# Attention phase of the fused layer: split of the first group's rotary sine product between GpSimd and VectorE, and new order of value projections, flat transposes and exponentials

A Trainium2 kernel in raw Bass, reviewed for correctness before it was run.

## The reference

~~~python
import numpy as np
import jax
import jax.numpy as jnp
def _softmax(x, axis=-1):
    return jax.nn.softmax(x, axis=axis)
def _gelu(x):
    return jax.nn.gelu(x, approximate=True)
def _silu(x):
    return jax.nn.silu(x)
def _sigmoid(x):
    return jax.nn.sigmoid(x)
def _layernorm(x, axis=-1, eps=1e-05):
    m = jnp.mean(x, axis=axis, keepdims=True)
    v = jnp.var(x, axis=axis, keepdims=True)
    return (x - m) / jnp.sqrt(v + eps)
def _scatter_add(tgt, idx, src, axis=0):
    return tgt.at[idx].add(src)
def _segment_sum(src, seg, n):
    return jax.ops.segment_sum(src, seg, n)
kernel_name = 'mk_early_fusion_d1_tok_img1024_r4_4831ce'
def setup_inputs(seed: int=0):
    np.random.seed(seed)
    _w = jnp.asarray
    def _rec_inputs():
        import jax
        import jax.numpy as jnp
        _rk = jax.random.key(seed)
        x = -0.00016672 + 0.999947 * jax.random.normal(jax.random.fold_in(_rk, 1), (16, 3, 96, 96), jnp.float32)
        txt = 0.434251 + 1.14597 * jax.random.normal(jax.random.fold_in(_rk, 2), (16, 32, 256), jnp.float32)
        return (x, txt)
    x, txt = _rec_inputs()
    def _L0_tok_setup():
        import jax, jax.numpy as jnp
        import numpy as np
        DIM = 256
        IMG = 96
        P = 16
        C = 3
        TEMP = 10000.0
        EPS = 1e-05
        PATCH_DIM = C * P * P
        HP = IMG // P
        def layernorm(x, gamma, beta):
            mu = jnp.mean(x, axis=-1, keepdims=True)
            var = jnp.var(x, axis=-1, keepdims=True)
            return (x - mu) * jax.lax.rsqrt(var + EPS) * gamma + beta
        def posemb_sincos_2d(h, w, dim, dtype):
            y, x = jnp.meshgrid(jnp.arange(h), jnp.arange(w), indexing='ij')
            omega = jnp.arange(dim // 4, dtype=jnp.float32) / (dim // 4 - 1)
            omega = 1.0 / TEMP ** omega
            y = y.reshape(-1)[:, None] * omega[None, :]
            x = x.reshape(-1)[:, None] * omega[None, :]
            pe = jnp.concatenate((jnp.sin(x), jnp.cos(x), jnp.sin(y), jnp.cos(y)), axis=1)
            return pe.astype(dtype)
        key = jax.random.key(seed)
        ks = jax.random.split(key, 8)
        B = 64
        img = jax.random.normal(ks[0], (B, C, IMG, IMG), dtype=jnp.float32)
        cls_token = jax.random.normal(ks[1], (1, 1, DIM), dtype=jnp.float32)
        cls_pos_embedding = jax.random.normal(ks[2], (1, 1, DIM), dtype=jnp.float32)
        ln1_g = jnp.ones((PATCH_DIM,), jnp.float32)
        ln1_b = jnp.zeros((PATCH_DIM,), jnp.float32)
        W = jax.random.normal(ks[3], (PATCH_DIM, DIM), dtype=jnp.float32) / np.sqrt(PATCH_DIM)
        bias = jnp.zeros((DIM,), jnp.float32)
        ln2_g = jnp.ones((DIM,), jnp.float32)
        ln2_b = jnp.zeros((DIM,), jnp.float32)
        return {'img': img, 'cls_token': cls_token, 'cls_pos_embedding': cls_pos_embedding, 'ln1_g': ln1_g, 'ln1_b': ln1_b, 'W': W, 'bias': bias, 'ln2_g': ln2_g, 'ln2_b': ln2_b}
    _L0_tok_all = _L0_tok_setup()
    _L0_tok_in = {k: v for k, v in _L0_tok_all.items() if k in ('cls_token', 'cls_pos_embedding', 'ln1_g', 'ln1_b', 'W', 'bias', 'ln2_g', 'ln2_b')}
    del _L0_tok_all
    def _L0_attn_setup():
        import jax, jax.numpy as jnp
        import numpy as np
        B, M, D = (8, 512, 256)
        def _rope_tables(m, d):
            i = jnp.arange(d // 2, dtype=jnp.float32)
            theta = jnp.power(jnp.float32(10000.0), -2.0 * (i - 1.0) / d)
            ang = jnp.arange(m, dtype=jnp.float32)[:, None] * theta[None, :]
            return (jnp.cos(ang), jnp.sin(ang))
        def _rotate(t, cos, sin):
            te, to = (t[..., 0::2], t[..., 1::2])
            re = te * cos + to * sin
            ro = -te * sin + to * cos
            return jnp.stack([re, ro], axis=-1).reshape(t.shape)
        key = jax.random.key(seed)
        kx, kq, kk, kv = jax.random.split(key, 4)
        x = jax.random.normal(kx, (B, M, D), dtype=jnp.float32)
        wq = jax.random.normal(kq, (D, D), dtype=jnp.float32) * 0.02
        wk = jax.random.normal(kk, (D, D), dtype=jnp.float32) * 0.02
        wv = jax.random.normal(kv, (D, D), dtype=jnp.float32) * 0.02
        return {'x': x, 'wq': wq, 'wk': wk, 'wv': wv}
    _L0_attn_all = _L0_attn_setup()
    _L0_attn_in = {k: v for k, v in _L0_attn_all.items() if k in ('wq', 'wk', 'wv')}
    del _L0_attn_all
    def _L0_ffn_setup():
        import jax, jax.numpy as jnp
        import numpy as np
        H, F, E_SHARED, E_ROUTED, K = (256, 1024, 1, 8, 2)
        def _expert(x, w_up, w_down):
            h = jax.nn.gelu(jnp.einsum('bsh,hf->bsf', x, w_up), approximate=False)
            return jnp.einsum('bsf,fh->bsh', h, w_down)
        key = jax.random.key(seed)
        ks = jax.random.split(key, 6)
        x = jax.random.normal(ks[0], (4, 512, H), dtype=jnp.float32)
        s = 0.02
        shared_up = jax.random.normal(ks[1], (E_SHARED, H, F), dtype=jnp.float32) * s
        shared_down = jax.random.normal(ks[2], (E_SHARED, F, H), dtype=jnp.float32) * s
        routed_up = jax.random.normal(ks[3], (E_ROUTED, H, F), dtype=jnp.float32) * s
        routed_down = jax.random.normal(ks[4], (E_ROUTED, F, H), dtype=jnp.float32) * s
        router_w = jax.random.normal(ks[5], (H, E_ROUTED), dtype=jnp.float32) * s
        return {'x': x, 'shared_up': shared_up, 'shared_down': shared_down, 'routed_up': routed_up, 'routed_down': routed_down, 'router_w': router_w}
    _L0_ffn_all = _L0_ffn_setup()
    _L0_ffn_in = {k: v for k, v in _L0_ffn_all.items() if k in ('shared_up', 'shared_down', 'routed_up', 'routed_down', 'router_w')}
    del _L0_ffn_all
    return {'x': x, 'txt': txt, 'L0_tok_cls_token': _L0_tok_in['cls_token'], 'L0_tok_cls_pos_embedding': _L0_tok_in['cls_pos_embedding'], 'L0_tok_ln1_g': _L0_tok_in['ln1_g'], 'L0_tok_ln1_b': _L0_tok_in['ln1_b'], 'L0_tok_W': _L0_tok_in['W'], 'L0_tok_bias': _L0_tok_in['bias'], 'L0_tok_ln2_g': _L0_tok_in['ln2_g'], 'L0_tok_ln2_b': _L0_tok_in['ln2_b'], 'L0_attn_wq': _L0_attn_in['wq'], 'L0_attn_wk': _L0_attn_in['wk'], 'L0_attn_wv': _L0_attn_in['wv'], 'L0_ffn_shared_up': _L0_ffn_in['shared_up'], 'L0_ffn_shared_down': _L0_ffn_in['shared_down'], 'L0_ffn_routed_up': _L0_ffn_in['routed_up'], 'L0_ffn_routed_down': _L0_ffn_in['routed_down'], 'L0_ffn_router_w': _L0_ffn_in['router_w']}
def reference(x, txt, L0_tok_cls_token, L0_tok_cls_pos_embedding, L0_tok_ln1_g, L0_tok_ln1_b, L0_tok_W, L0_tok_bias, L0_tok_ln2_g, L0_tok_ln2_b, L0_attn_wq, L0_attn_wk, L0_attn_wv, L0_ffn_shared_up, L0_ffn_shared_down, L0_ffn_routed_up, L0_ffn_routed_down, L0_ffn_router_w):
    import jax
    import jax.numpy as jnp
    def _L0_tok_ref(img, cls_token, cls_pos_embedding, ln1_g, ln1_b, W, bias, ln2_g, ln2_b):
        import jax, jax.numpy as jnp
        import numpy as np
        DIM = 256
        IMG = 96
        P = 16
        C = 3
        TEMP = 10000.0
        EPS = 1e-05
        PATCH_DIM = C * P * P
        HP = IMG // P
        def layernorm(x, gamma, beta):
            mu = jnp.mean(x, axis=-1, keepdims=True)
            var = jnp.var(x, axis=-1, keepdims=True)
            return (x - mu) * jax.lax.rsqrt(var + EPS) * gamma + beta
        def posemb_sincos_2d(h, w, dim, dtype):
            y, x = jnp.meshgrid(jnp.arange(h), jnp.arange(w), indexing='ij')
            omega = jnp.arange(dim // 4, dtype=jnp.float32) / (dim // 4 - 1)
            omega = 1.0 / TEMP ** omega
            y = y.reshape(-1)[:, None] * omega[None, :]
            x = x.reshape(-1)[:, None] * omega[None, :]
            pe = jnp.concatenate((jnp.sin(x), jnp.cos(x), jnp.sin(y), jnp.cos(y)), axis=1)
            return pe.astype(dtype)
        b = img.shape[0]
        x = img.reshape(b, C, HP, P, HP, P)
        x = jnp.transpose(x, (0, 2, 4, 3, 5, 1))
        x = x.reshape(b, HP, HP, PATCH_DIM)
        x = layernorm(x, ln1_g, ln1_b)
        x = jnp.einsum('bhwp,pd->bhwd', x, W) + bias
        x = layernorm(x, ln2_g, ln2_b)
        pe = posemb_sincos_2d(HP, HP, DIM, x.dtype)
        x = x.reshape(b, HP * HP, DIM) + pe[None]
        cls_tokens = jnp.broadcast_to(cls_token + cls_pos_embedding, (b, 1, DIM))
        return jnp.concatenate((cls_tokens, x), axis=1)
    def _L0_attn_ref(x, wq, wk, wv):
        import jax, jax.numpy as jnp
        import numpy as np
        B, M, D = (8, 512, 256)
        def _rope_tables(m, d):
            i = jnp.arange(d // 2, dtype=jnp.float32)
            theta = jnp.power(jnp.float32(10000.0), -2.0 * (i - 1.0) / d)
            ang = jnp.arange(m, dtype=jnp.float32)[:, None] * theta[None, :]
            return (jnp.cos(ang), jnp.sin(ang))
        def _rotate(t, cos, sin):
            te, to = (t[..., 0::2], t[..., 1::2])
            re = te * cos + to * sin
            ro = -te * sin + to * cos
            return jnp.stack([re, ro], axis=-1).reshape(t.shape)
        b, m, d = x.shape
        q = x @ wq.T
        k = x @ wk.T
        v = x @ wv.T
        cos, sin = _rope_tables(m, d)
        qr = _rotate(q, cos, sin)
        kr = _rotate(k, cos, sin)
        scale = 1.0 / jnp.sqrt(jnp.float32(d))
        scores = jnp.einsum('bqd,bkd->bqk', qr, kr) * scale
        attn = jax.nn.softmax(scores, axis=-1)
        return jnp.einsum('bqk,bkd->bqd', attn, v)
    def _L0_ffn_ref(x, shared_up, shared_down, routed_up, routed_down, router_w):
        import jax, jax.numpy as jnp
        import numpy as np
        H, F, E_SHARED, E_ROUTED, K = (256, 1024, 1, 8, 2)
        def _expert(x, w_up, w_down):
            h = jax.nn.gelu(jnp.einsum('bsh,hf->bsf', x, w_up), approximate=False)
            return jnp.einsum('bsf,fh->bsh', h, w_down)
        shared_out = jnp.zeros_like(x)
        for i in range(E_SHARED):
            shared_out = shared_out + _expert(x, shared_up[i], shared_down[i])
        probs = jax.nn.softmax(jnp.einsum('bsh,he->bse', x, router_w), axis=-1)
        top_k_prob, top_k_idx = jax.lax.top_k(probs, K)
        onehot = jax.nn.one_hot(top_k_idx, E_ROUTED, dtype=x.dtype)
        gates = jnp.einsum('bsk,bske->bse', top_k_prob, onehot)
        routed_out = jnp.zeros_like(x)
        for e in range(E_ROUTED):
            y = _expert(x, routed_up[e], routed_down[e])
            routed_out = routed_out + gates[..., e:e + 1] * y
        return shared_out + routed_out + x
    h = _L0_tok_ref(x, L0_tok_cls_token, L0_tok_cls_pos_embedding, L0_tok_ln1_g, L0_tok_ln1_b, L0_tok_W, L0_tok_bias, L0_tok_ln2_g, L0_tok_ln2_b)
    h = jnp.concatenate([h, txt], axis=1)
    h = h + _L0_attn_ref(_layernorm(h, axis=-1), L0_attn_wq, L0_attn_wk, L0_attn_wv)
    h = h + _L0_ffn_ref(_layernorm(h, axis=-1), L0_ffn_shared_up, L0_ffn_shared_down, L0_ffn_routed_up, L0_ffn_routed_down, L0_ffn_router_w)
    return h
_drawn_inputs = setup_inputs
def setup_inputs(seed=0):
    import zlib
    import numpy as np
    out = dict(_drawn_inputs(seed))
    spreads = {'L0_tok_ln1_g': (1.0, 0.2),
     'L0_tok_ln1_b': (0.0, 0.1),
     'L0_tok_bias': (0.0, 0.1),
     'L0_tok_ln2_g': (1.0, 0.2),
     'L0_tok_ln2_b': (0.0, 0.1)}
    factors = {'L0_attn_wq': 8.0,
     'L0_attn_wk': 8.0,
     'L0_ffn_routed_up': 4.599,
     'L0_ffn_routed_down': 4.481,
     'L0_ffn_router_w': 5.043}
    for name, (base, spread) in spreads.items():
        noise = np.random.default_rng([zlib.crc32(name.encode()), seed]).standard_normal(out[name].shape)
        drawn = base * np.exp(spread * noise) if base else spread * noise
        out[name] = jnp.asarray(drawn.astype(out[name].dtype))
    for name, factor in factors.items():
        out[name] = (out[name] * factor).astype(out[name].dtype)
    return out
~~~

## The kernel before

This version passed the check below.

Parts that the change does not touch are left out, as marked.

~~~python
from contextlib import ExitStack
import concourse.bass as bass
from concourse import mybir
F32 = mybir.dt.float32
F32R = mybir.dt.float32r
I32 = mybir.dt.int32
U32 = mybir.dt.uint32
ALU = mybir.AluOpType
ACT = mybir.ActivationFunctionType
AX = mybir.AxisListType
P = 128
NB, NPATCH, NTXT, D, F, NE = 16, 36, 32, 256, 1024, 8
SEQ = 1 + NPATCH + NTXT
T = NB * SEQ
PATCH = 768
EPS = 1e-5
KD = D // P
KF = F // P
TOK = 96
NTOK = NB * NPATCH // TOK
KP = PATCH // P
GB = 4
NG = NB // GB
GT = GB * SEQ
QSCALE = 1.0 / 16.0
NT = -(-T // P)
TPAD = NT * P
ROWS = [min(P, T - P * i) for i in range(NT)]
NBUF_FLAT = 3
LAG = 3
SG = 3
NSG = NT // SG
SN = SG * P
TILES = (2 * T - NE) // P + NE
XW = D + 5
C_TOK, C_EXP, C_GATE = D, D + 1, D + 3
CAP = -(-T // P)
RING = 3
EW = 2 * KD * F
UPW = KD * F
NX = NE + 1
S_VALID, S_RANK, S_THR, S_TILE = 0, NT, NT + NE, NT + NE + CAP
S_TOK = S_TILE + TILES
S_ONE = S_TOK + NT + 1
NSMALL = S_ONE + NE
def fusion_layer(nc, patches, txt, cls_token, cls_pos, ln1_gb, tok_w, tok_bias, ln2_g, ln2_b,
# ... lines 47 to 50 left out
    def sb(name, shape, dt=F32, where=ctx, side="left"):
        return where.enter_context(nc.sbuf_tensor(name, shape, dt, side=side))
    def sem(name):
        return ctx.enter_context(nc.semaphore(name))
    img_d = nc.dram_tensor("img_tokens", [NB * NPATCH, D], F32).ap()
    h2_d = nc.dram_tensor("h_after_attention", [T, D], F32).ap()
    slots_d = nc.dram_tensor("slots", [TILES * P, XW], F32).ap()
    with ctx:
# ... lines 59 to 91 left out
        ring0 = early.enter_context(nc.sbuf_tensor("ring0", [P, 2 * EW], F32))
# ... lines 93 to 109 left out
        wv2 = sb("wv2", [P, 2, KD, D], F32R, where=early)
        rope = sb("rope", [P, 2, SEQ], where=early)
        h = sb("h", [SEQ, NB, D], where=early)
        hn = sb("hn", [SEQ, GB, D], where=early)
# ... lines 114 to 117 left out
        hT = sb("hT", [P, 2, 2, KD, GT], F32R, where=early)
        qks = sb("qks", [P, 2, 2, GT], where=early)
        qsin = sb("qsin", [P, 2, 2, GT], where=early)
        qk = sb("qk", [P, 2, 2, GT], where=early)
        sc = sb("sc", [SEQ, GB, SEQ], where=early)
# ... lines 123 to 137 left out
        ps = ctx.enter_context(nc.psum_tensor("ps", [P, 8, 512], F32))
# ... lines 139 to 152 left out
        a_norm_in, a_low, a_w = sem("a_norm_in"), sem("a_low"), sem("a_w")
        a_qks, a_sin = sem("a_qks"), sem("a_sin")
        a_qk, a_rope, a_v, a_vs = (sem(n) for n in ("a_qk", "a_rope", "a_v", "a_vs"))
        a_scores, a_sub, a_exp, a_pT, a_pTs = (sem(n) for n in ("a_scores", "a_sub", "a_exp", "a_pT", "a_pTs"))
# ... lines 157 to 195 left out
        def _(sp):
# ... lines 197 to 206 left out
            sp.dma_start(wvs[:, :, :], wv.rearrange("(k p) d -> p k d", p=P)).then_inc(attn_w_in, 16)
            sp.dma_start(rope[:, :, :], c_rope).then_inc(rope_in, 16)
            sp.dma_start(small[:, :], c_small).then_inc(consts_in, 16)
            sp.dma_start(rw[:, :, :], router_w.rearrange("(k p) e -> p k e", p=P)).then_inc(router_in, 16)
            sp.wait_ge(cls_ready, 1)
            sp.dma_start(h[0:1, :, :], clsr[0:1, 2:3, :].to_broadcast([1, NB, D])).then_inc(text_in, 16)
            g = 0
            for i in range(NTOK):
                sp.wait_ge(t_done, i + 1)
                sp.dma_start(img_d[TOK * i:TOK * (i + 1), :], tt[:, i % 3, :]).then_inc(img_out[i], 16)
                while g < NG and NPATCH * GB * (g + 1) <= TOK * (i + 1):
                    for j in range(i + 1):
                        sp.wait_ge(img_out[j], 16)
# ... lines 220 to 224 left out
            sp.dma_start(slots_d.rearrange("(t p) w -> p t w", p=P),
                         gact[:, 0:1, 0:XW].to_broadcast([P, TILES, XW])).then_inc(slots_init, 16)
            sp.dma_start(out[T:T + P, :], gact[:, 0, 0:D]).then_inc(slots_init, 16)
            for g in range(NG):
# ... lines 229 to 256 left out
        def _(pool):
# ... lines 258 to 269 left out
            def split(x, part, c0, c1):
                pool.wait_ge(w_in[part], 16 * (x + 1))
                hi, lo = (ring[:, x % RING, v, UPW * part + c0:UPW * part + c1] for v in range(2))
                link(nc.gpsimd.tensor_scalar(hi, stage[:, part, c0:c1], 1.0, 0.0, ALU.mult, ALU.add))
                return nc.gpsimd.tensor_tensor(lo, stage[:, part, c0:c1], hi.bitcast(F32), ALU.subtract)
            def turn_done(x):
                pool.wait_ge(w_free, 2 * x + 2)
                pool.sem_inc(w_ready, 4)
            def prepare_half(x, part):
                if x > RING and part == 0:
                    pool.wait_ge(ffn_done, tiles_before(x - RING) + 1)
                    pool.sem_inc(slot_free, 1)
                elif x == RING and part == 0:
                    pool.wait_ge(ffn_done, 1)
                split(x, part, 0, UPW).then_inc(w_free, 1)
# ... lines 285 to 287 left out
            link(nc.gpsimd.memset(half_neg[:, :], -0.5))
            pool.sem_inc(half_ready, 1)
            nc.gpsimd.memset(hT_n[:, :, :, T:TPAD].bitcast(F32), 0.0).then_inc(pads, 1)
            def root(o, i, n, done):
# ... lines 292 to 295 left out
            for k in range(NTOK + 4):
# ... lines 297 to 299 left out
                if k == 3:
                    pool.wait_ge(tok_vec_in, 48)
                    pool.wait_ge(pe_in, 16)
                    link(nc.gpsimd.tensor_tensor(pe[:, :, :], pe[:, :, :],
                                                 vecs[:, 2:3, :].to_broadcast([TOK, NTOK, D]), ALU.add))
                    pool.wait_ge(cls_in, 32)
                    nc.gpsimd.tensor_tensor(clsr[:, 2, :], clsr[:, 0, :], clsr[:, 1, :], ALU.add).then_inc(cls_ready, 1)
                if k == NTOK + 3:
                    attention_root(1)
                i = k - 4
                if 0 <= i < NTOK:
                    pool.wait_ge(t_norm2, i + 1)
                    o = tt[:, i % 3, :]
                    link(nc.gpsimd.tensor_tensor(o, o, vecs[:, 1, :], ALU.mult))
                    nc.gpsimd.tensor_tensor(o, o, pe[:, i, :], ALU.add).then_inc(t_done, 1)
                if k == NTOK + 1:
                    attention_root(0)
                i = k - 3
                if 0 <= i < NTOK:
                    pool.wait_ge(t_stats2, i + 1)
                    root(trs[:, NTOK + i:NTOK + i + 1], tmv[:, NTOK + i, 1:2], TOK, t_rstd2)
                if k in (1, 2):
                    load_weights(k - 1)
            def attention_sin(g):
                if g == 0:
                    pool.wait_ge(rope_in, 16)
                if g >= 1:
                    pool.wait_ge(a_rope, g)
                for n in (1, 0):
                    pool.wait_ge(a_qks, 2 * g + 2 - n)
                    last = nc.gpsimd.tensor_tensor(
                        qsin[:, n, :, :].rearrange("p w (b s) -> p (w b) s", b=GB),
                        qks[:, n, :, :].rearrange("p w (b s) -> p (w b) s", b=GB),
                        rope[:, 1:2, :].to_broadcast([P, 2 * GB, SEQ]), ALU.mult)
                    last.then_inc(a_sin, 1)
            def flat_roots(g):
                for i in flat_tiles_after(g):
                    pool.wait_ge(f_stats, i + 1)
                    root(rs2[0:ROWS[i], i:i + 1], mv2[0:ROWS[i], i, 1:2], ROWS[i], f_rstd)
            def flat_bases(g):
                for i in flat_tiles_after(g):
                    pool.wait_ge(f_normed, i + 1)
                    r = ROWS[i]
                    nc.gpsimd.tensor_tensor(base[0:r, i, :], h2f[0:r, i % NBUF_FLAT, :], hx[0:r, i, 0:D],
                                            ALU.add).then_inc(f_base, 1)
            def shared_piece(n):
                part = n // 2
                last = split(0, part, UPW // 2 * (n % 2), UPW // 2 * (n % 2 + 1))
                if n % 2:
                    last.then_inc(w_free, 1)
                    if n == 3:
                        turn_done(0)
                    load_weights(part + 2)
            attention_root(2)
            attention_sin(0)
            pool.wait_ge(a_w, 1)
            pool.wait_ge(t_mm, NTOK)
            shared_piece(0)
            attention_root(3)
            for g in range(NG):
                if g + 1 < NG:
# ... lines 361 to 388 left out
            for t in range(TILES):
                if t >= 1:
                    pool.wait_ge(y_out, pool.value_load(additions[0:1, t:t + 1], min_val=16, max_val=16 * TILES))
                    pool.sem_inc(rows_free, 1)
                pool.wait_ge(y_ready, t + 1)
                pool.indirect_dma_start(out, bass.IndirectOffsetOnAxis(ap=dest[:, t:t + 1].bitcast(U32), axis=0),
                                        y_all[:, t, :], None, compute_op=ALU.add).then_inc(y_out, 16)
        @block.scalar
        def _(act):
# ... lines 398 to 426 left out
            def attention_halves(g):
                act.wait_ge(a_qk, g + 1)
                if g >= 1:
                    act.wait_ge(a_sin, 2 * g)
                    act.wait_ge(a_rope, g)
                for n in (1, 0):
                    nc.scalar.activation(qks[:, n, :, :], ps[:, 2 + 2 * n:4 + 2 * n, 0:GT], ACT.Copy).then_inc(a_qks, 1)
            def attention_values(g):
                act.wait_ge(a_v, g + 1)
                if g >= 2:
                    act.wait_ge(a_pv, g - 1)
                nc.scalar.activation(vv[:, g % 2, :, :].rearrange("p (a b) d -> p a (b d)", a=2),
                                     ps[0:SEQ, 6:8, :], ACT.Copy).then_inc(a_vs, 1)
            def attention_exp(g):
                act.wait_ge(a_sub, g + 1)
                if g >= 1:
                    act.wait_ge(a_pT, g)
                nc.scalar.activation(pr[:, :, :], sc[:, :, :], ACT.Exp, scale=QSCALE).then_inc(a_exp, 1)
            def flat_high(tiles):
                for i in tiles:
                    act.wait_ge(f_tr, i + 1)
                    nc.scalar.activation(hT_n[:, 0, :, P * i:P * i + ROWS[i]],
                                         ps[:, flat_bank[i], 0:KD * P].rearrange("p (k t) -> p k t", k=KD)[:, :, 0:ROWS[i]],
                                         ACT.Copy).then_inc(f_hi, 1)
            attention_norm(0)
            attention_copy(0)
            attention_norm(1)
            attention_halves(0)
            attention_values(0)
            attention_copy(1)
            attention_norm(2)
            for g in range(NG):
                attention_exp(g)
                if g == NG - 1:
                    flat_high(flat_tiles_after(g - 1))
                if g + 1 < NG:
                    attention_halves(g + 1)
                if g + 2 < NG:
                    attention_copy(g + 2)
                if g + 1 < NG:
                    flat_high(flat_tiles_after(g - 1))
                    attention_values(g + 1)
                if g + 3 < NG:
                    attention_norm(g + 3)
            def shared_act(n0, n1):
                for n in range(n0, n1):
                    act.wait_ge(s_up, n + 1)
                    if n >= 2:
                        act.wait_ge(s_lo, n - 1)
                    nc.scalar.activation(gact[:, n % 2, :], ps[:, up_bank[n % 2], 0:SN], ACT.Gelu).then_inc(s_act, 1)
            act.wait_ge(slots_init, 32)
            def logits_copy(q):
                act.wait_ge(l_turned, q + 1)
                nc.scalar.activation(lturn[:, SN * q:SN * (q + 1)], ps[0:NE, 7, 0:SN], ACT.Copy).then_inc(l_taken, 1)
            shared_act(0, 5)
            flat_high(flat_tiles_after(NG - 1))
            logits_copy(0)
            shared_act(5, 6)
            flat_high(flat_tiles_after(NG)[:-1])
            logits_copy(1)
            flat_high(flat_tiles_after(NG)[-1:])
            shared_act(6, KF)
            logits_copy(2)
            act.wait_ge(r_sub, 1)
            nc.scalar.activation(rout[:, 1, :], rout[:, 0, :], ACT.Exp).then_inc(r_exp, 1)
            shared_act(KF, NSG * KF)
            def x_high(s, c, first=False):
                act.wait_ge(x_tr, s + 3)
                if not (first and s < 0):
                    act.wait_ge(e_up, 2 * s + 2)
                nc.scalar.activation(xgT[:, c, 0, :, :], ps[:, 4, 0:KD * P].rearrange("p (k t) -> p k t", k=KD),
                                     ACT.Copy).then_inc(x_hi, 1)
# ... lines 499 to 505 left out
            def step(s, c, first=False, x=True, up=True, tr=True):
                if x:
                    x_high(s, c, first)
                if up:
                    if not (first and s < 1):
                        act.wait_ge(e_tr, 2 * s)
                    for half in range(2):
# ... lines 513 to 515 left out
                if tr:
                    if not (first and s < 2):
                        act.wait_ge(ffn_done, s)
                    for half in range(2):
# ... lines 520 to 525 left out
        def _(te):
# ... lines 527 to 564 left out
            def attention_qk(g):
# ... lines 566 to 576 left out
                last.then_inc(a_qk, 1)
            def attention_v(g):
                if g >= 1:
                    te.wait_ge(a_sub, g)
# ... lines 581 to 619 left out
            def x_transposes(s, c, first=False):
                te.wait_ge(x_in[c], 8 * s + (32 - 8 * c))
                if not (first and s < -1):
                    te.wait_ge(x_lo, s + 2)
                for k in range(KD):
                    last = transpose(ps[:, 4, P * k:P * (k + 1)], xg[:, c, P * k:P * (k + 1)], P)
                last.then_inc(x_tr, 1)
            def x_transposes(s, c, first=False):
                te.wait_ge(x_in[c], 8 * s + (32 - 8 * c))
                if not (first and s < -1):
                    te.wait_ge(x_lo, s + 2)
                for k in range(KD):
# ... lines 632 to 663 left out
                                  ).then_inc(s_up, 1)
            def shared_down(n0, n1):
                for n in range(n0, n1):
                    q, f = n // KF, n % KF
                    te.wait_ge(s_lo, n + 1)
                    if n == 0:
                        te.wait_ge(a_h2, NG)
                    elif f == 0:
                        te.wait_ge(s_base, SG * q)
                    for j in range(SG):
                        a = [hid[:, v, f, P * j:P * (j + 1)] for v in range(2)]
                        b = [ring[:, 0, v, UPW + D * f:UPW + D * (f + 1)] for v in range(2)]
                        for m, (x, y) in enumerate(((0, 0), (0, 1), (1, 0))):
                            last = nc.tensor.matmul(ps[:, down_bank[j], 0:D], a[x], b[y], start=f == 0 and m == 0,
                                                    stop=f == KF - 1 and m == 2)
                    last.then_inc(s_down, 1)
            def shared_steps(n0, n1):
                for n in range(n0, n1):
                    shared_up(n, n + 1)
                    shared_down(n - LAG, n - LAG + 1)
            attention_transposes(0)
            attention_qk(0)
            attention_v(0)
            attention_transposes(1)
            attention_scores(0)
            for g in range(NG - 1):
                attention_qk(g + 1)
                attention_probs(g)
                if g + 2 < NG:
                    attention_transposes(g + 2)
                flat_transposes(flat_tiles_after(g - 1))
                attention_v(g + 1)
                attention_out(g)
                attention_scores(g + 1)
            flat_transposes(flat_tiles_after(NG - 2))
            attention_probs(NG - 1)
            te.wait_ge(w_ready, 4)
            te.wait_ge(f_lo, len([i for i in range(NT) if needs[i] < NG - 1]))
            shared_up(0, 1)
            attention_out(NG - 1)
            shared_up(1, 3)
            te.wait_ge(pads, 1)
            shared_steps(3, 5)
            flat_transposes(flat_tiles_after(NG - 1))
            router(0)
            shared_steps(5, 7)
            flat_transposes(flat_tiles_after(NG)[:-1])
            router(1)
            flat_transposes(flat_tiles_after(NG)[-1:])
            shared_steps(7, 8)
            router(2)
            router_turn()
            shared_steps(8, 11)
            te.wait_ge(r_mask, 1)
            te.wait_ge(f_lo, NT)
            nc.tensor.matmul(ps[:, 6, 0:NE * (NT + 1)], upper, rsel[:, :], start=True, stop=False)
            for i in range(NT):
                last = nc.tensor.matmul(ps[:, 6, NE * (i + 1):NE * (NT + 1)].rearrange("p (n e) -> p n e", e=NE), ones,
                                        rsel[:, NE * i:NE * (i + 1)].unsqueeze(1).to_broadcast([P, NT - i, NE]),
                                        start=False, stop=i == NT - 1)
            last.then_inc(r_prefix, 1)
            shared_steps(11, NSG * KF)
# ... lines 726 to 732 left out
            te.wait_ge(s_down, NSG * KF)
            te.sem_inc(ffn_done, 1)
            def step(s, c, first=False, x=True, up=True, tr=True):
                if x:
                    x_transposes(s, c, first)
                if up:
                    te.wait_ge(x_lo, s + 2)
                    if first and s == -1:
                        turn = first_turn
                    else:
# ... lines 743 to 746 left out
                    for half in range(2):
                        if not (first and s < 0):
                            te.wait_ge(e_act, 2 * s + (1 + half))
                        split_product(ps[:, hidden_bank + half, :],
# ... lines 751 to 753 left out
                if tr:
                    if first and s == 0:
                        te.wait_ge(s_base, NT)
                    for half in range(2):
                        te.wait_ge(e_act, 2 * s + (1 + half))
                        if not (first and s < 1):
                            te.wait_ge(e_lo, 2 * s + (half - 1))
                        for k in range(4):
                            f = 4 * half + k
                            last = transpose(ps[:, turned_bank + half, P * k:P * (k + 1)], hg[:, c, P * f:P * (f + 1)], P)
                        last.then_inc(e_tr, 1)
                if not (first and s < 1):
                    te.wait_ge(e_lo, 2 * s)
                    if not (first and s < 2):
                        te.wait_ge(y_ready, s - 1)
                    turn = te.value_load(eplace[0:1, bass.ds(s - 1, 1)], min_val=4, max_val=4 * NX + RING)
# ... lines 770 to 777 left out
        def _(dve):
            v = nc.vector
            link_count = [0]
            def link(ins):
                link_count[0] += 1
                ins.then_inc(s_dve, 1)
                dve.wait_ge(s_dve, link_count[0])
            def tok_stats(i):
                dve.wait_ge(patches_in[i], 16)
                for j in range(2):
                    last = v.bn_stats(tst[:, i, 6 * j:6 * j + 6], xp[:, i, 384 * j:384 * (j + 1)])
                link(last)
                link(v.bn_aggr(tmv[:, i, :], tst[:, i, :]))
                v.tensor_scalar(tmv[:, i, 1:2], tmv[:, i, 1:2], EPS, None, ALU.add).then_inc(t_stats, 1)
            def tok_norm(i):
                dve.wait_ge(t_rstd, i + 1)
                v.tensor_scalar(xp[:, i, :], xp[:, i, :], tmv[:, i, 0:1], trs[:, i:i + 1], ALU.subtract,
                                ALU.mult).then_inc(t_normed, 1)
            def tok_stats2(i):
                dve.wait_ge(t_mm, i + 1)
                if i == 0:
                    dve.wait_ge(tok_vec_in, 48)
                if i >= 3:
                    dve.wait_ge(img_out[i - 3], 16)
                n = NTOK + i
                link(v.tensor_tensor(tt[:, i % 3, :], ps[0:TOK, 4 + i % 2, 0:D], vecs[:, 0, :], ALU.add))
                link(v.bn_stats(tst[:, n, 0:6], tt[:, i % 3, :]))
                link(v.bn_aggr(tmv[:, n, :], tst[:, n, 0:6]))
                v.tensor_scalar(tmv[:, n, 1:2], tmv[:, n, 1:2], EPS, None, ALU.add).then_inc(t_stats2, 1)
            def tok_norm2(i):
                dve.wait_ge(t_rstd2, i + 1)
                v.tensor_scalar(tt[:, i % 3, :], tt[:, i % 3, :], tmv[:, NTOK + i, 0:1], trs[:, NTOK + i:NTOK + i + 1],
                                ALU.subtract, ALU.mult).then_inc(t_norm2, 1)
            cos = rope[:, 0:1, :].to_broadcast([P, 2 * GB, SEQ])
            def attention_front(g):
                dve.wait_ge(h_in[g], 16)
                if g == 0:
                    dve.wait_ge(text_in, 32)
                for b in range(GB):
                    last = v.bn_stats(ast[:, g, b, :], h[:, GB * g + b, :])
                link(last)
                for b in range(GB):
                    last = v.bn_aggr(amv[:, g, b, :], ast[:, g, b, :])
                link(last)
                v.tensor_scalar(amv[:, g, :, 1], amv[:, g, :, 1], EPS, None, ALU.add).then_inc(a_stats, 1)
            def attention_bias(g):
                dve.wait_ge(a_rstd, g + 1)
                v.scalar_tensor_tensor(out=anb[:, g, :], in0=amv[:, g, :, 0], scalar=-1.0, in1=ars[:, g, :],
                                       op0=ALU.mult, op1=ALU.mult).then_inc(a_norm_in, 1)
            def attention_low(g):
                dve.wait_ge(a_hT, g + 1)
                v.tensor_tensor(hT[:, g % 2, 1, :, :], ps[:, 0:2, 0:GT], hT[:, g % 2, 0, :, :].bitcast(F32),
                                ALU.subtract).then_inc(a_low, 1)
            def attention_weights():
                dve.wait_ge(attn_w_in, 48)
                v.tensor_copy(wqk2[:, 0, :, :, :], wqk[:, :, :, :])
                link(v.tensor_copy(wv2[:, 0, :, :], wvs[:, :, :]))
                v.tensor_tensor(wqk2[:, 1, :, :, :], wqk[:, :, :, :], wqk2[:, 0, :, :, :].bitcast(F32), ALU.subtract)
                v.tensor_tensor(wv2[:, 1, :, :], wvs[:, :, :], wv2[:, 0, :, :].bitcast(F32),
                                ALU.subtract).then_inc(a_w, 1)
            def attention_rope(g):
                if g == 0:
                    dve.wait_ge(rope_in, 16)
                else:
                    dve.wait_ge(a_scores, g)
                wide = lambda x: x.rearrange("p w (b s) -> p (w b) s", b=GB)
                for n in (1, 0):
                    dve.wait_ge(a_qks, 2 * g + 2 - n)
                    last = v.tensor_tensor(wide(qk[:, n, :, :]), wide(qks[:, n, :, :]), cos, ALU.mult)
                link(last)
                if 1 <= g < NG - 1:
                    attention_low(g + 1)
                dve.wait_ge(a_sin, 2 * g + 1)
                link(v.tensor_tensor(qk[:, 0, :, :], qk[:, 0, :, :], qsin[:, 1, :, :], ALU.add))
                dve.wait_ge(a_sin, 2 * g + 2)
                v.tensor_tensor(qk[:, 1, :, :], qk[:, 1, :, :], qsin[:, 0, :, :], ALU.subtract).then_inc(a_rope, 1)
            def attention_softmax(g):
                dve.wait_ge(a_scores, g + 1)
                s3 = ps[0:SEQ, 7, 0:GT].rearrange("p (b s) -> p b s", b=GB)
                link(v.tensor_reduce(asm[:, 0, :], s3, AX.X, ALU.max))
                if g >= 1:
                    dve.wait_ge(a_exp, g)
                v.tensor_tensor(sc[:, :, :], s3, asm[:, 0, :].unsqueeze(2).to_broadcast([SEQ, GB, SEQ]),
                                ALU.subtract).then_inc(a_sub, 1)
            def attention_sums(g):
                dve.wait_ge(a_exp, g + 1)
                link(v.tensor_reduce(asm[:, 1, :], pr[:, :, :], AX.X, ALU.add))
                link(v.reciprocal(asm[:, 2, :], asm[:, 1, :]))
            def attention_probs(g):
                dve.wait_ge(a_pT, g + 1)
                if g >= 1:
                    dve.wait_ge(a_pv, g)
                v.tensor_copy(prT[:, :, :], ps[0:SEQ, 6, 0:GT].rearrange("p (b s) -> p b s", b=GB)).then_inc(a_pTs, 1)
            def attention_end(g):
                dve.wait_ge(a_pv, g + 1)
                for b in range(GB):
                    last = v.scalar_tensor_tensor(
                        out=h[:, GB * g + b, :], in0=ps[0:SEQ, b // 2, D * (b % 2):D * (b % 2 + 1)],
                        scalar=asm[:, 2, b:b + 1], in1=h[:, GB * g + b, :], op0=ALU.mult, op1=ALU.add)
                last.then_inc(a_h2, 1)
            def flat_stats(i):
# ... lines 879 to 883 left out
            def flat_norm(i):
                r = ROWS[i]
                dve.wait_ge(f_rstd, i + 1)
                v.tensor_scalar(hx[0:r, i, 0:D], h2f[0:r, i % NBUF_FLAT, :], mv2[0:r, i, 0:1], rs2[0:r, i:i + 1], ALU.subtract,
                                ALU.mult).then_inc(f_normed, 1)
            def flat_low(tiles):
                for i in tiles:
# ... lines 891 to 981 left out
            n3 = lambda a: a.rearrange("p (n e) -> p n e", e=NE)
            over_e = lambda a: a.unsqueeze(2).to_broadcast([P, NT, NE])
            rank = small[:, S_RANK:S_RANK + NE].unsqueeze(1).to_broadcast([P, NT, NE])
            dve.wait_ge(logits, 1)
            lg = n3(ps[:, 7, SN:SN + NT * NE])
# ... lines 987 to 990 left out
            link(v.reciprocal(rsm[:, 2, :], rsm[:, 1, :]))
            link(v.tensor_tensor(n3(rout[:, 2, :]), n3(rout[:, 1, :]), over_e(rsm[:, 2, :]), ALU.mult))
            for k in range(2):
                pk, gk = rout[:, 2 + k, :], rsm[:, 3 + k, :]
                pick = rpick[:, k, :]
                link(v.tensor_reduce(gk, n3(pk), AX.X, ALU.max))
                link(v.tensor_tensor(n3(rout[:, 4, :]), n3(pk), over_e(gk), ALU.is_equal))
                link(v.tensor_tensor(n3(rout[:, 4, :]), n3(rout[:, 4, :]), rank, ALU.mult))
                link(v.tensor_reduce(rsm[:, 5 + k, :], n3(rout[:, 4, :]), AX.X, ALU.max))
                link(v.tensor_tensor(n3(pick), over_e(rsm[:, 5 + k, :]), rank, ALU.is_equal))
                if k == 0:
                    link(v.scalar_tensor_tensor(out=rout[:, 3, :], in0=pick, scalar=-2.0, in1=pk,
                                                op0=ALU.mult, op1=ALU.add))
            link(v.tensor_tensor(rsel[:, 0:NE * NT], rpick[:, 0, :], rpick[:, 1, :], ALU.add))
            v.memset(rsel[:, NE * NT:], 0.0)
            link(v.tensor_tensor(n3(rsel[:, 0:NE * NT]), n3(rsel[:, 0:NE * NT]),
                                 over_e(small[:, S_VALID:S_VALID + NT]), ALU.mult))
            for k in range(2):
                v.tensor_copy(hx[:, :, C_GATE + k], rsm[:, 3 + k, :])
                last = v.tensor_scalar(hx[:, :, C_EXP + k], rsm[:, 5 + k, :], -1.0, float(NE), ALU.mult, ALU.add)
            last.then_inc(r_mask, 1)
            shared_parts(KF, KF + 1)
# ... lines 1013 to 1016 left out
            c3 = rcmp[:, :].rearrange("p (e k) -> p e k", k=CAP)
            link(v.tensor_tensor(c3, rtab[:, 0, :].unsqueeze(2).to_broadcast([P, NE, CAP]),
                                 small[:, S_THR:S_THR + CAP].unsqueeze(1).to_broadcast([P, NE, CAP]), ALU.is_gt))
            link(v.tensor_reduce(rtab[:, 1, :], c3, AX.X, ALU.add))
            link(v.tensor_tensor_scan(rtab[:, 2, :], small[:, S_ONE:S_ONE + NE], rtab[:, 1, :], 0.0, ALU.mult, ALU.add))
            link(v.tensor_tensor(rtab[:, 3, :], rtab[:, 2, :], rtab[:, 1, :], ALU.subtract))
            link(v.tensor_scalar(rtab[:, 3, :], rtab[:, 3, :], float(P), None, ALU.mult))
            link(v.tensor_tensor(n3(rout[:, 5, :]), n3(ps[:, 6, 0:NE * NT]),
                                 rtab[:, 3, :].unsqueeze(1).to_broadcast([P, NT, NE]), ALU.add))
            for k in range(2):
                link(v.tensor_tensor(rout[:, 6 + k, :], rout[:, 5, :], rpick[:, k, :], ALU.mult))
                link(v.tensor_reduce(rsm[:, k, :], n3(rout[:, 6 + k, :]), AX.X, ALU.add))
                link(v.tensor_copy(slot_i[:, k, :], rsm[:, k, :]))
            v.tensor_copy(tend_int[:, :], rtab[0:1, 2, :]).then_inc(r_slots, 1)
            shared_parts(KF + 2, KF + 4)
            e3 = ecmp[:, :].rearrange("p (t e) -> p t e", e=NE)
            link(v.tensor_tensor(e3, small[:, S_TILE:S_TILE + TILES].unsqueeze(2).to_broadcast([P, TILES, NE]),
                                 rtab[:, 2, :].unsqueeze(1).to_broadcast([P, TILES, NE]), ALU.is_ge))
            link(v.tensor_reduce(etab[:, :], e3, AX.X, ALU.add))
            link(v.tensor_scalar(etab[:, :], etab[:, :], float(NE - 1), None, ALU.min))
            link(v.tensor_scalar(ekeep[:, 0, :], etab[0:1, :], float(RING - 1), float(-RING), ALU.is_ge, ALU.mult))
            link(v.tensor_scalar(ekeep[:, 1, :], etab[0:1, :], float(2 * RING - 1), float(-RING), ALU.is_ge, ALU.mult))
            link(v.tensor_tensor(ekeep[:, 0, :], ekeep[:, 0, :], ekeep[:, 1, :], ALU.add))
            link(v.tensor_scalar(ekeep[:, 1, :], etab[0:1, :], 5.0, 5.0, ALU.mult, ALU.add))
            v.tensor_tensor(eplace[:, :], ekeep[:, 0, :], ekeep[:, 1, :], ALU.add).then_inc(r_tiles, 1)
            shared_parts(KF + 4, 2 * KF + 2)
            shared_end(SG, 2 * SG)
            def x_low(s, c, first=False):
                dve.wait_ge(x_in[c], 8 * s + (32 - 8 * c))
                et = etab[:, bass.ds(s + 2, 1)]
                if not (first and s < 0):
                    dve.wait_ge(x_meta, s + 1)
                v.scalar_tensor_tensor(out=junk[:, c, :], in0=xg[:, c, C_EXP:C_EXP + 2], scalar=et,
                                       in1=xg[:, c, C_GATE:C_GATE + 2], op0=ALU.is_equal, op1=ALU.mult,
                                       accum_out=gate[:, bass.ds(s + 2, 1)])
                v.tensor_copy(dest[:, bass.ds(s + 2, 1)], xg[:, c, C_TOK:C_TOK + 1]).then_inc(x_meta, 1)
# ... lines 1053 to 1059 left out
            tile_no = small[0:1, S_TILE:S_TILE + TILES]
            link(v.tensor_tensor(e3[0:1], e3[0:1], rtab[0:1, 2, :].unsqueeze(1).to_broadcast([1, TILES, NE]), ALU.mult))
            link(v.tensor_reduce(ytab[:, 0, :], e3[0:1], AX.X, ALU.max))
            link(v.scalar_tensor_tensor(out=ytab[:, 1, :], in0=tile_no, scalar=rtab[0:1, 2, NE - 1:NE], in1=tile_no,
                                        op0=ALU.is_ge, op1=ALU.mult))
            link(v.tensor_tensor(ytab[:, 0, :], ytab[:, 0, :], ytab[:, 1, :], ALU.max))
            v.tensor_scalar(additions[:, :], ytab[:, 0, :], 1.0, 16.0, ALU.max, ALU.mult).then_inc(r_additions, 1)
            def step(s, c, first=False, x=True, up=True, tr=True):
                if x:
                    x_low(s, c, first)
                if tr:
                    for half in range(2):
                        dve.wait_ge(e_hi, 2 * s + (1 + half))
                        v.tensor_tensor(hgT[:, c, 1, 4 * half:4 * half + 4, :],
                                        ps[:, turned_bank + half, :].rearrange("p (k t) -> p k t", k=4),
                                        hgT[:, c, 0, 4 * half:4 * half + 4, :].bitcast(F32),
                                        ALU.subtract).then_inc(e_lo, 1)
                if not (first and s < 1):
                    dve.wait_ge(ffn_done, s + 1)
                    dve.wait_ge(x_meta, s)
                    v.tensor_scalar(y_all[:, bass.ds(s - 1, 1), :].rearrange("p a d -> p (a d)"), ps[:, 5, 0:D],
                                    gate[:, bass.ds(s - 1, 1)], None, ALU.mult).then_inc(y_ready, 1)
            run_steps(dve, step)
def kernel(**inputs):
# ... lines 1084 to 1102 left out
    ya, xa = (v.reshape(-1)[:, None].astype(f32) * omega[None, :] for v in (yy, xx))
    pe = np.concatenate([np.sin(xa), np.cos(xa), np.sin(ya), np.cos(ya)], 1).astype(f32)
    pe = pe[np.arange(NB * NPATCH) % NPATCH].reshape(NTOK, TOK, D).transpose(1, 0, 2)
    theta = np.power(f32(10000.0), (f32(-2.0) * (np.arange(D // 2, dtype=f32) - f32(1.0)) / f32(D)).astype(f32)).astype(f32)
    angle = theta[:, None] * np.arange(SEQ, dtype=f32)[None, :]
    rope = np.stack([np.cos(angle), np.sin(angle)], 1).astype(f32)
    arrays = {
        "patches": patches, "txt": a["txt"], "cls_token": a["tok_cls_token"].reshape(1, D),
# ... lines 1111 to 1114 left out
        "w_dn": down.reshape(NX, KF, P, D).transpose(0, 2, 1, 3).reshape(NX, P, UPW),
        "router_w": a["ffn_router_w"], "c_mats": mats, "c_small": small, "c_pe": pe, "c_rope": rope,
    }
    nc = bacc.Bacc("TRN2", target_bir_lowering=False, num_devices=1)
    data, args = {}, {}
    for name, v in arrays.items():
        data[f"in_{name}"] = np.ascontiguousarray(v)
        args[name] = nc.dram_tensor(f"in_{name}", v.shape, F32, kind="ExternalInput").ap()
    args["out"] = nc.dram_tensor("out_tokens", (T + P, D), F32, kind="ExternalOutput").ap()
# ... lines 1124 to 1127 left out
~~~

## The change

For the first attention group the two sine products of the rotary embedding are shared. GpSimd still forms the one for `n = 1`, while VectorE forms the one for `n = 0`, which shortens the wait before the first scores. GpSimd still raises `a_sin` twice, so all later counts keep their values. On TensorE and ScalarE the value projection of the next group moves ahead of the flat-tile transposes and their evacuation. In the last group the flat tiles are evacuated before the exponential, to fill the wait for the scores.

~~~diff
--- before.py
+++ after.py
@@ -326,8 +326,11 @@
                 if g >= 1:
                     pool.wait_ge(a_rope, g)
                 for n in (1, 0):
                     pool.wait_ge(a_qks, 2 * g + 2 - n)
+                    if g == 0 and n == 0:
+                        pool.sem_inc(a_sin, 1)
+                        break
                     last = nc.gpsimd.tensor_tensor(
                         qsin[:, n, :, :].rearrange("p w (b s) -> p (w b) s", b=GB),
                         qks[:, n, :, :].rearrange("p w (b s) -> p (w b) s", b=GB),
                         rope[:, 1:2, :].to_broadcast([P, 2 * GB, SEQ]), ALU.mult)
@@ -455,18 +458,18 @@
             attention_values(0)
             attention_copy(1)
             attention_norm(2)
             for g in range(NG):
-                attention_exp(g)
                 if g == NG - 1:
                     flat_high(flat_tiles_after(g - 1))
+                attention_exp(g)
                 if g + 1 < NG:
                     attention_halves(g + 1)
                 if g + 2 < NG:
                     attention_copy(g + 2)
                 if g + 1 < NG:
+                    attention_values(g + 1)
                     flat_high(flat_tiles_after(g - 1))
-                    attention_values(g + 1)
                 if g + 3 < NG:
                     attention_norm(g + 3)
             def shared_act(n0, n1):
                 for n in range(n0, n1):
@@ -690,10 +693,10 @@
                 attention_qk(g + 1)
                 attention_probs(g)
                 if g + 2 < NG:
                     attention_transposes(g + 2)
+                attention_v(g + 1)
                 flat_transposes(flat_tiles_after(g - 1))
-                attention_v(g + 1)
                 attention_out(g)
                 attention_scores(g + 1)
             flat_transposes(flat_tiles_after(NG - 2))
             attention_probs(NG - 1)
@@ -807,9 +810,9 @@
             def tok_norm2(i):
                 dve.wait_ge(t_rstd2, i + 1)
                 v.tensor_scalar(tt[:, i % 3, :], tt[:, i % 3, :], tmv[:, NTOK + i, 0:1], trs[:, NTOK + i:NTOK + i + 1],
                                 ALU.subtract, ALU.mult).then_inc(t_norm2, 1)
-            cos = rope[:, 0:1, :].to_broadcast([P, 2 * GB, SEQ])
+            cos, sin = (rope[:, n:n + 1, :].to_broadcast([P, 2 * GB, SEQ]) for n in range(2))
             def attention_front(g):
                 dve.wait_ge(h_in[g], 16)
                 if g == 0:
                     dve.wait_ge(text_in, 32)
@@ -843,8 +846,10 @@
                 wide = lambda x: x.rearrange("p w (b s) -> p (w b) s", b=GB)
                 for n in (1, 0):
                     dve.wait_ge(a_qks, 2 * g + 2 - n)
                     last = v.tensor_tensor(wide(qk[:, n, :, :]), wide(qks[:, n, :, :]), cos, ALU.mult)
+                if g == 0:
+                    last = v.tensor_tensor(wide(qsin[:, 0, :, :]), wide(qks[:, 0, :, :]), sin, ALU.mult)
                 link(last)
                 if 1 <= g < NG - 1:
                     attention_low(g + 1)
                 dve.wait_ge(a_sin, 2 * g + 1)
~~~

## The check

The check is the build for the chip, then a run in the instruction-level simulator with its race detector on. The run must end, and the outputs must be finite and agree with the reference within bounds. The ways it can end:

A. it passes
B. a data race: two accesses to the same memory (SBUF, PSUM or DRAM) that nothing orders, a PSUM bank conflict among them
C. a semaphore race: a wait that different increments can meet, or an increment or clear that is not ordered with a wait and can change what the wait sees
D. deadlock or hang: instructions wait on each other for ever, whether the build finds the cycle, the simulator stops, or the run times out
E. NaN or inf turns up in an output or on the way
F. wrong values: finite, but they differ from the reference by more than the check allows
G. a read of memory that was never written or still holds another tile's data, or an access out of bounds
H. the build refuses the kernel: no space, an operand or instruction that the hardware rules do not allow, or a check of the builder such as low-precision accumulation
I. the chip stops the program with an error

## The review, before the run

**`a_sin` in group 0 (least trust).** Before the change, both increments of a group were attached to GpSimd products, so they arrived in completion order. VectorE could read `a_sin >= 1` as "`qsin[:, 1]` is written".

Now GpSimd runs this for g = 0:
- wait `a_qks >= 1`;
- start `tensor_tensor` into `qsin[:, 1]`, with `last.then_inc(a_sin, 1)` on completion;
- wait `a_qks >= 2`;
- `pool.sem_inc(a_sin, 1)`.

The last step is a bare sequencer increment. The Trainium skill's PSUM page says that the sequencer waits only for earlier instructions to be dispatched, so such an increment is no completion signal. Nothing between the product and `sem_inc` waits for the product: `a_qks` comes from ScalarE.

The elsewhere visible uses are guarded. `link(nc.gpsimd.memset(half_neg...))` precedes `sem_inc(half_ready, 1)`, `wait_ge(w_free, 2 * x + 2)` precedes `sem_inc(w_ready, 4)`, and `te.wait_ge(s_down, ...)` precedes `sem_inc(ffn_done, 1)`.

Sizes: each half is 2·276 = 552 fp32 per partition. The GpSimd two-input product takes about 552·2.6/1.2 ≈ 1.2 µs. ScalarE's second copy from PSUM takes about (172+552)/1.2 ≈ 0.6 µs. So `a_qks` can reach 2, and the bare increment can fire, while the product is still running.

VectorE then does `dve.wait_ge(a_sin, 2 * g + 1)`, that is `>= 1`, and reads `qsin[:, 1]`. Either increment meets that wait, and only one of them covers the write. VectorE has three products of roughly 0.73 µs each before it, so the values are probably right in simulated time. The order still rests on timing alone. A detector should object to the semaphore, or else to the uncovered read of `qsin[:, 1]`.

**Other uses of `a_sin`.** The total stays at 2 per group. ScalarE's `act.wait_ge(a_sin, 2 * g)` needs both increments, so for g = 1 it does cover GpSimd's read of `qks`. VectorE's `>= 2` wait is likewise complete, but it comes after the doubtful read.

**`qsin[:, 0]` in group 0.** VectorE writes it after `a_qks >= 2` and `rope_in`; `link(last)` waits for it, and VectorE reads it later. GpSimd overwrites it for g = 1 only after `a_rope >= 1`. Safe.

**`qks` reuse.** VectorE's extra read precedes the `a_rope` increment, and `attention_halves(1)` waits for `a_rope >= 1`. Safe.

**Shapes and numerics.** `sin` is `rope[:, 1:2, :]` broadcast to [P, 8, 69], the same view GpSimd used. fp32 throughout, same product. The two SBUF inputs both start at partition 0.

**TensorE and ScalarE order.** TensorE issues `attention_v(g + 1)` and then the flat transposes. ScalarE evacuates `attention_values(g + 1)` and then `flat_high`. The two orders match. `attention_v(g + 1)` waits for `a_sub >= g + 1`, produced from scores of the previous trip. `attention_values(g + 1)` waits for `a_pv >= g`, also from the previous trip.

The remaining risk is hidden. If VectorE's loop put `flat_low` ahead of `attention_probs(g)`, or if flat tiles used banks 6 and 7, the swap could cycle or collide. Putting the probability copy first is the natural order, since `attention_out(g)` needs it.

**Last group.** `flat_high` now precedes `attention_exp(NG - 1)`. TensorE already issues `flat_transposes(flat_tiles_after(NG - 2))` before `attention_probs(NG - 1)`. This is safe unless VectorE waits for that exponential before normalising those tiles, which its left-out loop would have to do.

**Memory, build, NaN.** No new tensor, no new operand kind, and both halves of `qsin` are written. GpSimd touches no PSUM.

Chances: A 0.19, B 0.21, C 0.47, D 0.08, E 0.01, F 0.01, G 0.01, H 0.01, I 0.01.

Forecast: C.

## The result

The version failed with a semaphore race.

~~~text
SemaphoreRace: DVE (I-4091) waits for semaphore $149 a_sin >= 1, which can be met by Pool (I-255) (incremented it to 1) and also by Pool (I-257) (incremented it to 2): on hardware the wait may pass after either.
~~~

## The repair

A later version passed the same check. Against the failing version:

~~~diff
--- before.py
+++ after.py
@@ -319,28 +319,24 @@
                     pool.wait_ge(t_stats2, i + 1)
                     root(trs[:, NTOK + i:NTOK + i + 1], tmv[:, NTOK + i, 1:2], TOK, t_rstd2)
                 if k in (1, 2):
                     load_weights(k - 1)
             def attention_sin(g):
                 if g == 0:
                     pool.wait_ge(rope_in, 16)
                 if g >= 1:
                     pool.wait_ge(a_rope, g)
-                for n in (1, 0):
+                for n in (1, 0) if g >= 1 else (1,):
                     pool.wait_ge(a_qks, 2 * g + 2 - n)
-                    if g == 0 and n == 0:
-                        pool.sem_inc(a_sin, 1)
-                        break
-                    last = nc.gpsimd.tensor_tensor(
+                    nc.gpsimd.tensor_tensor(
                         qsin[:, n, :, :].rearrange("p w (b s) -> p (w b) s", b=GB),
                         qks[:, n, :, :].rearrange("p w (b s) -> p (w b) s", b=GB),
-                        rope[:, 1:2, :].to_broadcast([P, 2 * GB, SEQ]), ALU.mult)
-                    last.then_inc(a_sin, 1)
+                        rope[:, 1:2, :].to_broadcast([P, 2 * GB, SEQ]), ALU.mult).then_inc(a_sin, 1 if g >= 1 else 2)
             def flat_roots(g):
                 for i in flat_tiles_after(g):
                     pool.wait_ge(f_stats, i + 1)
                     root(rs2[0:ROWS[i], i:i + 1], mv2[0:ROWS[i], i, 1:2], ROWS[i], f_rstd)
             def flat_bases(g):
                 for i in flat_tiles_after(g):
                     pool.wait_ge(f_normed, i + 1)
                     r = ROWS[i]
                     nc.gpsimd.tensor_tensor(base[0:r, i, :], h2f[0:r, i % NBUF_FLAT, :], hx[0:r, i, 0:D],
~~~

## Why

**The fault.** The change put a bare increment beside an increment on completion, on the same semaphore. For g = 0, `attention_sin` on GpSimd now runs as follows.

1. `pool.wait_ge(a_qks, 1)`, from `2 * g + 2 - n` with n = 1.
2. The `tensor_tensor` into `qsin[:, 1]`, with `last.then_inc(a_sin, 1)`, which takes effect when the product completes.
3. `pool.wait_ge(a_qks, 2)`, with n = 0.
4. `pool.sem_inc(a_sin, 1)`, then `break`.

Step 4 is not tied to the end of step 2. The wait in step 3 is on `a_qks`, which ScalarE raises from its copies, so it says nothing about the GpSimd product.

VectorE's `dve.wait_ge(a_sin, 2 * g + 1)` asks for 1 only when g = 0, so that is the wait in the message. In the run, I-255 took the semaphore to 1 and I-257 took it to 2. These are the first two increments of `a_sin`, so they are the product and the bare increment. With the `a_qks` wait between them, the spacing of the numbers fits steps 2 to 4.

Had step 4 landed first, the value would also have been 1. VectorE would then have read `qsin[:, 1, :, :]` in its add with no cover for the write. The tool objects to exactly this: the wait "may pass after either".

The old code also put two increments on `a_sin` in this trip. Both were completions of consecutive GpSimd products, and that version passed.

**The repair.** Two pieces of it remove the fault.

- `for n in (1, 0) if g >= 1 else (1,):` drops the n = 0 trip for g = 0, and with it the bare `sem_inc`.
- `.then_inc(a_sin, 1 if g >= 1 else 2)` makes the one remaining product raise the semaphore by 2 when it completes.

In group 0 a single increment now meets both `a_sin >= 1` and `a_sin >= 2`, and it fires after `qsin[:, 1]` is written. This is a cure, because the order is carried by the producer itself. The total per group stays 2. ScalarE's `act.wait_ge(a_sin, 2 * g)` and VectorE's later waits therefore keep their meaning.

GpSimd no longer waits for `a_qks >= 2` in group 0, and it does not need to. VectorE makes that product, and for g = 1 GpSimd first waits for `a_rope >= 1`.

Dropping the name `last` is only tidying. The repair leaves alone VectorE's new sine product and the new order on TensorE and ScalarE. All of that is in the version that passed, so none of it caused the failure.

**Another form, not run.** VectorE could wait for `a_sin >= 2` before its first add in group 0. That value needs both increments, so it would also cover the product.

**Not settled.** The run does not show whether any value was wrong. It gives only the order product first, bare increment second. Nor does it show whether a data race on `qsin[:, 1]` would have been reported next.

## On a chip

It can do harm: if the bare increment lands while the GpSimd product is still running, VectorE may add a `qsin[:, 1]` that is not fully written, and group 0 gets wrong rotated queries or keys. This rests on the Trainium skill's PSUM page, by which a sequencer-only increment waits only for earlier instructions to be dispatched, and on the code, where nothing else orders the product before that read; no chip run is shown.

## The review in hindsight

The forecast was right, and the deciding step was "Either increment meets that wait, and only one of them covers the write." It followed from asking what the wait before `pool.sem_inc(a_sin, 1)` proves and finding that `a_qks` comes from ScalarE.

One estimate was not a worst case. The review counted "three products of roughly 0.73 µs each" in VectorE's favour. The first of them needs only `a_qks >= 1`, so only two must follow the second ScalarE copy.

The estimate also leaves out a late GpSimd. If GpSimd reached `attention_sin(0)` after both copies were done, the bare increment would follow the dispatch of the product at once, and VectorE might already be standing at the wait. The margin could then be nothing. The forecast did not depend on this.

The doubts about left-out lines (bank use by the flat tiles, VectorE's order of `flat_low` and `attention_probs`, the last group's `flat_high`) did not come true. The repaired version keeps those reorderings and passed.

## What to carry to other kernels

When work moves from one engine to another and a bare increment is left behind to keep the counts, find every wait below the full count and ask which increments can meet it. A bare sequencer increment with no explicit drain before it shows that earlier engine instructions were dispatched and that the waits before it were met, not by itself that those instructions completed, so where a wait needs a particular completion, check that a bare increment on the same semaphore cannot stand in for it. Putting the whole count on the producing instruction kept all later waits unchanged here and passed the check in the simulator; the Trainium skill's page Trainium Kernel Development and Optimization lists compute increments as by 1, and no chip run of the increment of 2 is shown.
